# A change to a kernel

A Trainium2 kernel in Tile. Each change is traced through the code before it is run; then its result is given, and at the end why.

## The inputs

From the reference program:

~~~python
kernel_name = 'mk_gnn_ffn_d1_gnn_r16_0bcf02'
def setup_inputs(seed: int=0):
    np.random.seed(seed)
    _w = jnp.asarray
    def _rec_inputs():
        import jax
        import jax.numpy as jnp
        _gk = jax.random.key(seed)
        x = -0.0002117 + 1 * jax.random.normal(jax.random.fold_in(_gk, 1), (6250, 256), jnp.float32)
        _s = jax.random.randint(jax.random.fold_in(_gk, 2), (50000,), 0, 6250, jnp.int32)
        _d = jax.random.randint(jax.random.fold_in(_gk, 3), (50000,), 0, 6250, jnp.int32)
        _loop = jnp.arange(6250, dtype=jnp.int32)
        src = jnp.concatenate([_s, _d, _loop])
        dst = jnp.concatenate([_d, _s, _loop])
        _o = jnp.argsort(dst, stable=True)
        src = src[_o]
        dst = dst[_o]
        return (x, src, dst)
    x, src, dst = _rec_inputs()
    def _L0_gnn_setup():
        import jax, jax.numpy as jnp
        import numpy as np
        N_NODES = 6250
        N_EDGES = 100000
        IN_FEATS = 256
        OUT_FEATS = 256
        key = jax.random.key(seed)
        k1, k2, k3, k4, k5, k6 = jax.random.split(key, 6)
        h = jax.random.normal(k1, (N_NODES, IN_FEATS), dtype=jnp.float32)
        norm = jax.random.uniform(k2, (N_NODES, 1), dtype=jnp.float32)
        W = jax.random.normal(k3, (OUT_FEATS, IN_FEATS), dtype=jnp.float32) * (1.0 / np.sqrt(IN_FEATS))
        b = jax.random.normal(k4, (OUT_FEATS,), dtype=jnp.float32) * 0.01
        src = jax.random.randint(k5, (N_EDGES,), 0, N_NODES, dtype=jnp.int32)
        dst = jax.random.randint(k6, (N_EDGES,), 0, N_NODES, dtype=jnp.int32)
        return {'h': h, 'norm': norm, 'W': W, 'b': b, 'src': src, 'dst': dst}
    _L0_gnn_all = _L0_gnn_setup()
    _L0_gnn_in = {k: v for k, v in _L0_gnn_all.items() if k in ('W', 'b')}
    del _L0_gnn_all
    def _L0_ffn_setup():
        import jax, jax.numpy as jnp
        import numpy as np
        B, S, D, H, E, K = (8, 512, 256, 1024, 8, 2)
        key = jax.random.key(seed)
        ks = jax.random.split(key, 7)
        s_in = 1.0 / np.sqrt(D)
        s_hid = 1.0 / np.sqrt(H)
        return {'x': jax.random.normal(ks[0], (B, S, D), dtype=jnp.float32), 'Wg': jax.random.uniform(ks[1], (E, D), jnp.float32, -s_in, s_in), 'bg': jax.random.uniform(ks[2], (E,), jnp.float32, -s_in, s_in), 'W1': jax.random.uniform(ks[3], (E, H, D), jnp.float32, -s_in, s_in), 'b1': jax.random.uniform(ks[4], (E, H), jnp.float32, -s_in, s_in), 'W2': jax.random.uniform(ks[5], (E, D, H), jnp.float32, -s_hid, s_hid), 'b2': jax.random.uniform(ks[6], (E, D), jnp.float32, -s_hid, s_hid)}
    _L0_ffn_all = _L0_ffn_setup()
    _L0_ffn_in = {k: v for k, v in _L0_ffn_all.items() if k in ('Wg', 'bg', 'W1', 'b1', 'W2', 'b2')}
    del _L0_ffn_all
    return {'x': x, 'src': src, 'dst': dst, 'L0_gnn_W': _L0_gnn_in['W'], 'L0_gnn_b': _L0_gnn_in['b'], 'L0_ffn_Wg': _L0_ffn_in['Wg'], 'L0_ffn_bg': _L0_ffn_in['bg'], 'L0_ffn_W1': _L0_ffn_in['W1'], 'L0_ffn_b1': _L0_ffn_in['b1'], 'L0_ffn_W2': _L0_ffn_in['W2'], 'L0_ffn_b2': _L0_ffn_in['b2']}
~~~

## The kernel

This version passes the check below. Parts that the changes do not touch are left out, as marked.

~~~python
from contextlib import ExitStack
import concourse.bass as bass
import concourse.tile as tile
from concourse import mybir
from concourse._compat import with_exitstack
F32 = mybir.dt.float32
BF16 = mybir.dt.bfloat16
F16 = mybir.dt.float16
I32 = mybir.dt.int32
U32 = mybir.dt.uint32
SP = mybir.EngineType.SP
ACT = mybir.EngineType.Activation
AF = mybir.ActivationFunctionType
OP = mybir.AluOpType
PSUM = bass.MemoryType.PSUM
DRAM = bass.MemoryType.DRAM
P = 128
N = 6250
NT = 49
NP = NT * P
LAST = N - (NT - 1) * P
D = 256
E = 106250
NC = 831
PADS = NC * P - E
NE = 8
H = 1024
HB = H // P
EPS = 1e-5
FT = 256
CAP = 27 * FT
# ... lines 32 to 57 stand in the diff
ANY_HC = 16
ANY_LAG = 8
ANY_STEPS = (2 * N + NE * (FT - 1)) // FT
def ranges():
    found = []
    for c in range(NC):
# ... lines 64 to 66 left out
        lo = next(n for n in range(N) if 17 * (n + 1) + off(n + 1) > c * P)
        hi = max(n for n in range(lo, min(N, lo + 400)) if 17 * n - off(n) <= c * P + P - 1)
        found.append((lo, hi))
    return found
def windows():
    found = []
    for c, (lo, hi) in enumerate(ranges()):
        if not found or hi >= found[-1][0] + P:
            found.append((min(lo // Q * Q, NP - P), []))
        assert found[-1][0] <= lo and hi < found[-1][0] + P
        found[-1][1].append(c)
    assert all(a[0] < b[0] for a, b in zip(found, found[1:])) and found[-1][0] % P == 0
    return found
WINDOWS = windows()
# ... lines 81 to 87 stand in the diff
        t, p = divmod(n0, P)
        n = min({0: 128, 64: 64}.get(p, 32), n1 - n0)
        parts.append((t, p, p + n))
        n0 += n
    return parts
class Shared:
    pass
def root(nc, pool, y, v, shape):
    r = pool.tile(shape, F32, name="rs")
    nc.scalar.activation(r, v, AF.Sqrt)
    nc.vector.reciprocal(y, r)
    s = pool.tile(shape, F32, name="rs2")
    nc.vector.tensor_mul(s, y, y)
    nc.vector.tensor_mul(s, s, v)
    nc.vector.tensor_scalar(s, s, -0.5, 1.5, op0=OP.mult, op1=OP.add)
    nc.vector.tensor_mul(y, y, s)
@with_exitstack
def in_order(ctx: ExitStack, tc: tile.TileContext, g: Shared, srcT, dstT, low):
    nc = tc.nc
    dram = ctx.enter_context(tc.tile_pool(name="fdram", bufs=1, space=DRAM))
    table = dram.tile([NP, 2 * D], F16, name="ftable")
    hq = dram.tile([NE * P, CAP, 2], F32, name="fhq")
    yq = dram.tile([P + USUAL * FT, D], F32, name="fyq")
    keep = ctx.enter_context(tc.tile_pool(name="fkeep", bufs=1))
# ... lines 112 to 115 left out
    below = keep.tile([P, P], BF16, name="below")
    every = keep.tile([P, P], BF16, name="every")
# ... lines 118 to 120 left out
    at = keep.tile([P, NT, 2], F32, name="at")
    bounds = keep.tile([P, NT, 2], F32, name="bounds")
# ... lines 123 to 125 left out
    filled = keep.tile([P, NE], F32, name="filled")
# ... lines 127 to 129 left out
    ordered = keep.tile([P, 2 * P + SLOTS, 2], F32, name="ordered")
    most = keep.tile([P, NE], F32, name="most")
# ... lines 132 to 134 left out
    with (tc.manual_schedule(), tc.tile_pool(name="fdeg", bufs=2) as deg,
          tc.tile_pool(name="fdegp", bufs=1, space=PSUM) as degp):
        dst = deg.tile([P, NC], I32, name="dst", bufs=1)
        nc.sync.dma_start(dst, dstT)
        base = deg.tile([P, NC], I32, name="base", bufs=1)
        nc.scalar.dma_start(base, low)
        for t in range(0, NT, GROUP):
            full = min(GROUP, NT - 1 - t)
# ... lines 143 to 148 left out
        nc.sync.dma_start(gbs, g.gb.to_broadcast([P, D]))
        nc.scalar.dma_start(wg, g.Wg.rearrange("(k p) e -> p k e", p=P))
        nc.scalar.dma_start(bgs, g.bg.to_broadcast([P, NE]))
        nc.gpsimd.iota(g.col_i, pattern=[[1, 2 * P]], base=0, channel_multiplier=0)
        nc.gpsimd.iota(g.jp, pattern=[[1, P]], base=0, channel_multiplier=-1)
        nc.gpsimd.iota(g.pid_i, pattern=[[0, 1]], base=0, channel_multiplier=1)
        nc.vector.memset(g.blank, 0.0)
# ... lines 156 to 162 stand in the diff
        rel = deg.tile([P, NC], I32, name="rel", bufs=1)
        nc.vector.tensor_sub(rel, dst, base)
        part2 = deg.tile([P, NC], I32, name="part2", bufs=1)
        nc.vector.tensor_scalar(part2, rel, 15, None, op0=OP.bitwise_and)
        lo = deg.tile([P, NC], BF16, name="lo", bufs=1)
        nc.scalar.activation(lo, part2, AF.Copy)
        part = deg.tile([P, NC], I32, name="part", bufs=1)
        nc.vector.tensor_scalar(part, rel, 4, None, op0=OP.arith_shift_right)
        hi = deg.tile([P, NC], BF16, name="hi", bufs=1)
        nc.scalar.activation(hi, part, AF.Copy)
        nc.scalar.activation(g.rel, rel, AF.Copy)
# ... lines 174 to 181 stand in the diff
        t0 = 0
        for step, t1 in DONE:
            nc.gpsimd.memset(bounds[:, t0:t1, :], float(P + (step + 1) * FT))
            t0 = t1
        nc.gpsimd.memset(every, 1.0)
        nc.gpsimd.memset(ordered, 0.0)
        nc.gpsimd.memset(most, 0.0)
        for key, held in keeps.items():
# ... lines 190 to 196 stand in the diff
        c16 = deg.tile([16, 2, NT, 8], F16, name="c16", bufs=1)
        cut = deg.tile([P, 2, NT], F32, name="cut", bufs=1)
        def look(n):
            nonlocal seen
# ... lines 201 to 225 stand in the diff
            count = counts.pop(k).rearrange("l (t h) -> l t h", h=8)
            nc.vector.tensor_copy(c16[:, 0, t0:t1, :], count)
            nc.vector.tensor_sub(c16[:, 1, t0:t1, :], count, c16[:, 0, t0:t1, :])
        pds, cols = {}, {}
        def degrees(k0, k1):
            t0, t1 = k0 * GROUP, k1 * GROUP
            pds[k0] = degp.tile([P, t1 - t0], F32, name="pd")
            for h in range(8):
                for i in range(2):
                    nc.tensor.matmul(pds[k0], fold[:, h, :], c16[:, i, t0:t1, h],
                                     start=(h + i == 0), stop=(h + i == 8))
        def moments(k0, k1):
            t0, t1 = k0 * GROUP, k1 * GROUP
            n = t1 - t0
            v = deg.tile([P, 2, n], F32, name="v")
            nc.vector.tensor_scalar(v[:, 1], pds.pop(k0), 1.0, None, op0=OP.max)
            twice = deg.tile([P, n], F32, name="twice")
            nc.vector.tensor_add(twice, st[:, t0:t1, 1], st[:, t0:t1, 4])
            apart = deg.tile([P, n], F32, name="apart")
            nc.vector.tensor_sub(apart, st[:, t0:t1, 1], st[:, t0:t1, 4])
            nc.vector.scalar_tensor_tensor(apart, apart, 0.25, apart, op0=OP.mult, op1=OP.mult)
            nc.vector.tensor_add(v[:, 0], st[:, t0:t1, 2], st[:, t0:t1, 5])
            nc.vector.scalar_tensor_tensor(v[:, 0], v[:, 0], 1.0 / D, apart, op0=OP.mult, op1=OP.add)
            nc.vector.tensor_scalar(v[:, 0], v[:, 0], EPS, None, op0=OP.add)
            r = deg.tile([P, 2, n], F32, name="rs")
            nc.scalar.activation(r, v, AF.Sqrt)
            cols[k0] = twice, v, r
        def columns(k0, k1):
            t0, t1 = k0 * GROUP, k1 * GROUP
            twice, v, r = cols.pop(k0)
            rt = deg.tile([P, 2, t1 - t0], F32, name="rt")
            nc.vector.reciprocal(rt, r)
            nc.vector.scalar_tensor_tensor(r, rt, -0.5, rt, op0=OP.mult, op1=OP.mult)
            nc.vector.tensor_mul(r, r, v)
            nc.vector.scalar_tensor_tensor(rt, r, 1.5, rt, op0=OP.add, op1=OP.mult)
            times, plus = cut[:, 0, t0:t1], cut[:, 1, t0:t1]
            nc.vector.scalar_tensor_tensor(times, rt[:, 0], UP, rt[:, 1], op0=OP.mult, op1=OP.mult)
            nc.vector.scalar_tensor_tensor(twice, twice, 0.5, times, op0=OP.mult, op1=OP.mult)
            nc.vector.scalar_tensor_tensor(plus, rt[:, 1], UP * SHIFT, twice, op0=OP.mult, op1=OP.subtract)
            nc.vector.tensor_scalar(g.norm[:, t0:t1], rt[:, 1], 1.0 / UP, None, op0=OP.mult)
        hf, tab = {}, {}
        def scaled(k):
            hf[k] = deg.tile([P, GROUP, D], F32, name="hf", bufs=3)
            for i in range(GROUP):
                t = k * GROUP + i
                if k >= SHARED and i >= 4:
                    nc.vector.tensor_scalar(hf[k][:, i, :], g.xr[:, t, :], cut[:, 0, t:t + 1], cut[:, 1, t:t + 1],
                                            op0=OP.mult, op1=OP.add)
                else:
                    nc.scalar.activation(hf[k][:, i, :], g.xr[:, t, :], AF.Identity, bias=cut[:, 1, t:t + 1],
                                         scale=cut[:, 0, t:t + 1])
# ... lines 277 to 327 stand in the diff
        nc.vector.tensor_scalar(below, g.jp, 0.0, None, op0=OP.is_gt)
        nc.vector.tensor_scalar(head, g.col_f[:, :NE], float(CAP), None, op0=OP.mult)
        nc.vector.tensor_copy(filled, head)
        nc.vector.tensor_copy(taken, head)
        nc.vector.tensor_scalar(valid, g.pid, float(LAST), None, op0=OP.is_lt)
        nc.vector.tensor_scalar(dump, valid, -float(2 * QR), float(2 * QR), op0=OP.mult, op1=OP.add)
    wts = ctx.enter_context(tc.tile_pool(name="fwts", bufs=3))
    work = ctx.enter_context(tc.tile_pool(name="fwork", bufs=2))
    psp = ctx.enter_context(tc.tile_pool(name="fpsp", bufs=2, space=PSUM))
    rowp = tc.tile_pool(name="frow", bufs=ROWS)
    rows, masks, sums = {}, {}, {}
    h2s, slots, columns_of = {}, {}, {}
# ... lines 340 to 343 left out
    def gather(c):
        rows[c] = rowpool.tile([P, 2 * D], F16, name="rows")
        nc.gpsimd.indirect_dma_start(
            out=rows[c], out_offset=None, in_=table[:, :],
            in_offset=bass.IndirectOffsetOnAxis(ap=g.src[:, c:c + 1], axis=0))
    def mask(c):
        masks[c] = work.tile([P, P], F16, name="mask", bufs=MASKS + 3)
        r = (P - BASE[c] % P) % P
        nc.vector.tensor_scalar(masks[c], g.col_b[:, r:r + P], g.rel[:, c:c + 1], None, op0=OP.is_equal)
    def add_up(c):
        w = WINDOW[c]
        chunks = WINDOWS[w][1]
        if c == chunks[0]:
            sums[w] = psp.tile([P, 2 * D], F32, name="ps")
        nc.tensor.matmul(sums[w], masks.pop(c), rows.pop(c), start=(c == chunks[0]), stop=(c == chunks[-1]))
    def centre():
        part = keep.tile([P, P], F32, name="part")
        nc.vector.memset(part, 1.0 / D)
        pm = psp.tile([P, D], F32, name="pt", bufs=1)
        for k in range(2):
            nc.tensor.matmul(pm, part, gw[:, k, :D], start=(k == 0), stop=(k == 1))
# ... lines 365 to 405 left out
        for step in range(USUAL - SHORT, USUAL):
# ... lines 407 to 427 left out
    def turn_sum(t):
        pt = psp.tile([P, 2, P], F32, name="pt", bufs=1)
# ... lines 430 to 437 left out
        pl = psp.tile([P, D + NE], F32, name="pt", bufs=1)
# ... lines 439 to 441 left out
    def route(t):
# ... lines 443 to 445 left out
        nc.vector.scalar_tensor_tensor(xt, pl[:, :D], g.norm[:, t:t + 1], xt, op0=OP.mult, op1=OP.add)
        score = work.tile([P, NE], F32, name="score")
        nc.vector.scalar_tensor_tensor(score, pl[:, D:], g.norm[:, t:t + 1], xg[:, t, :], op0=OP.mult, op1=OP.add)
        yield
# ... lines 450 to 454 left out
        nc.vector.tensor_scalar(v, mv[:, 1:2], EPS, None, op0=OP.add)
        yield
# ... lines 457 to 459 left out
        nc.vector.tensor_scalar(guess, half, -1.0, float(0x5f3759df), op0=OP.mult, op1=OP.add)
# ... lines 461 to 464 left out
        for i in range(3):
            if i == 1:
                yield
            nc.vector.tensor_scalar(r, rstd, rstd, vh, op0=OP.mult, op1=OP.mult)
            nc.vector.tensor_scalar(rstd, r, 1.5, rstd, op0=OP.add, op1=OP.mult)
        yield
        nc.vector.scalar_tensor_tensor(score, minus, mv[:, 0:1], score, op0=OP.mult, op1=OP.add)
        sc = work.tile([P, NE], F32, name="sc")
        nc.vector.scalar_tensor_tensor(sc, score, rstd, bgs, op0=OP.mult, op1=OP.add)
# ... lines 474 to 476 left out
        nc.vector.max_index(ix, mx, sc)
        ixf = work.tile([P, 2], F32, name="ixf")
        nc.vector.tensor_copy(ixf, ix[:, 0:2])
        yield
        sel = work.tile([P, 2, NE], F32, name="sel")
        for j in range(2):
# ... lines 483 to 491 stand in the diff
            nc.vector.tensor_scalar(front, front, valid, None, op0=OP.mult)
        ex = work.tile([P, 1], F32, name="ex")
        nc.vector.tensor_sub(ex, mx[:, 1:2], mx[:, 0:1])
        nc.scalar.activation(ex, ex, AF.Exp)
        yield
        for _ in range(LATE[t]):
# ... lines 498 to 509 stand in the diff
        nc.vector.reciprocal(pr[:, 0:1], pr[:, 1:2])
        nc.vector.tensor_mul(pr[:, 1:2], ex, pr[:, 0:1])
        col = work.tile([1, 2, NE], I32, name="col")
        nc.vector.tensor_sub(col[:, 0], filled[0:1, :], head[0:1, :])
        columns_of[t] = col
# ... lines 515 to 529 stand in the diff
        slots[t] = work.tile([P, 2 * P], F32, name="slots", bufs=1)
        nc.vector.tensor_scalar(slots[t], g.places, slotf[:, 0:1], None, op0=OP.is_equal)
        nc.vector.scalar_tensor_tensor(slots[t], g.places, slotf[:, 1:2], slots[t], op0=OP.is_equal, op1=OP.add)
        yield
        sort(t)
        yield
        posf = pos[:, t, :]
        for j in range(2):
            nc.vector.scalar_tensor_tensor(scr, sel[:, j], 1.0, place, op0=OP.mult, op1=OP.mult,
                                           accum_out=posf[:, j:j + 1])
        if t == NT - 1:
            nc.vector.tensor_scalar(posf, posf, dump, None, op0=OP.add)
        nc.vector.tensor_scalar(at[:, t, :], posf, float(LATER), None, op0=OP.add)
        if t == NT - 1:
            nc.vector.tensor_scalar(at[:, t, :], at[:, t, :], valid, None, op0=OP.mult)
# ... lines 545 to 547 left out
    def sort(t):
        px = psp.tile([P, 2, 2 * P], F32, name="px", bufs=1)
# ... lines 550 to 552 left out
    def send(t):
        col = columns_of.pop(t)
        why = "a queue never holds more than all nodes, nor a tile more than two rows for each"
        to = nc.values_load_multi_w_load_instructions(
            col[:, 0], engines=(SP,), min_val=0, max_val=CAP - SLOTS, skip_runtime_bounds_check_because=why)[1]
        of = nc.values_load_multi_w_load_instructions(
            col[:, 1], engines=(SP,), min_val=0, max_val=2 * P, skip_runtime_bounds_check_because=why)[1]
        for e in range(NE):
            nc.sync.dma_start(hq[e * P:(e + 1) * P, bass.ds(to[e], SLOTS), :], ordered[:, bass.ds(of[e], SLOTS), :])
# ... lines 562 to 568 stand in the diff
        nc.vector.tensor_sub(left, filled, taken)
        lm = work.tile([P, NE], F32, name="lm")
        nc.vector.max(lm, left)
        li = work.tile([P, NE], U32, name="li")
        nc.vector.max_index(li, lm, left)
        lf = work.tile([P, 1], F32, name="lf")
        nc.vector.tensor_copy(lf, li[:, 0:1])
        yield
        which = work.tile([P, NE], F32, name="which")
        nc.vector.tensor_scalar(which, g.col_f[:, :NE], lf, None, op0=OP.is_equal)
        upto = work.tile([P, NE], F32, name="upto")
        nc.vector.scalar_tensor_tensor(upto, taken, float(n), filled, op0=OP.add, op1=OP.min)
        assert seen == placed
        first = work.tile([P, NE], F32, name="first")
        nc.vector.scalar_tensor_tensor(first, upto, -float(n), head, op0=OP.add, op1=OP.max)
        yield
        of = work.tile([P, 3], F32, name="of")
        scr = work.tile([P, NE], F32, name="scr")
        for i, v in enumerate((first, taken, upto)):
            nc.vector.scalar_tensor_tensor(scr, which, 1.0, v, op0=OP.mult, op1=OP.mult, accum_out=of[:, i:i + 1])
        go = work.tile([P, 2], I32, name="go", bufs=5)
        nc.vector.tensor_scalar(go[:, 0:1], lf, float(P), None, op0=OP.mult)
        nc.vector.scalar_tensor_tensor(go[:, 1:2], lf, -float(CAP), of[:, 0:1], op0=OP.mult, op1=OP.add)
        steps[step] = dict(go=go, known=seen)
        yield
        more = work.tile([P, NE], F32, name="more")
        nc.vector.tensor_sub(more, upto, taken)
        nc.vector.tensor_mul(more, more, which)
        nc.vector.tensor_add(taken, taken, more)
        assert known >= seen
        to = work.tile([P, 1], F32, name="to")
        nc.vector.tensor_scalar(to, of[:, 0:1], -1.0, float(P + step * FT - LATER), op0=OP.mult, op1=OP.add)
        mine = work.tile([P, NT, 2], F32, name="mine")
# ... lines 602 to 607 stand in the diff
        f["w1"] = wts.tile([P, W1C], F32, name="w1")
        nc.sync.dma_start(f["w1"], g.W1[bass.ds(f["we"], P), :])
    def load_rows(step):
        f = steps[step]
        assert sent >= f["known"]
        col = nc.values_load(f["go"][0:1, 1:2], engines=(SP,), min_val=0, max_val=CAP - FT)
        f["xT"] = work.tile([P, FT, 2], F32, name="xT", bufs=4)
        n = rows_of(step)
        nc.sync.dma_start(f["xT"][:, :n, :], hq[bass.ds(f["we"], P), bass.ds(col, n), :])
# ... lines 617 to 620 left out
    def fetch(step):
        for _ in choose(step):
            yield
            if step in steps and "w1" not in steps[step]:
                load_first(step)
        while sent < steps[step]["known"]:
            yield
        load_rows(step)
        load_second(step)
    def up(step, b):
# ... lines 631 to 633 left out
        if b == 0:
            f["hid"] = work.tile([P, HB, FT], F32, name="hid")
        if b % 2 == 0:
            f["ph"] = psp.tile([P, 2, FT], F32, name="ph")
# ... lines 638 to 649 left out
            f["py"] = psp.tile([P, D], F32, name="py")
        for b in (2 * (i % 4), 2 * (i % 4) + 1):
            nc.tensor.matmul(f["py"], f["hid"][:, b, a * P:(a + 1) * P], f["w2"][:, b * D:(b + 1) * D],
                             start=(b == 0), stop=(b == HB - 1))
        if i % 4 == 3:
            y = work.tile([P, D], F32, name="y", bufs=4)
            nc.vector.tensor_add(y, f["py"], f["w2"][:, HB * D:])
# ... lines 657 to 663 left out
    def plan_at(s, fn, *args):
        tasks.setdefault(s, []).append((fn, args))
    def run(parts):
        for _ in parts:
            pass
    def in_parts(s, fn, *args):
        def part(s):
            if next(parts, True) is None:
                tasks.setdefault(s + 1, []).insert(0, (part, (s + 1,)))
        parts = fn(*args)
        plan_at(s, part, s)
    earliest = {}
    for t in range(NT):
        s = FINAL[t] + 1
        plan_at(s + 4, turn_sum, t)
        plan_at(s + 7, linear, t)
        in_parts(s + 8, route, t)
        s += LATE[t]
        for i, step in enumerate(k for k, tile in enumerate(FOLLOWS) if tile == t):
            in_parts(s + 17 + 4 * i, fetch, step)
# ... lines 684 to 691 left out
    plan_at(30, clear_results)
    chosen = loaded1 = loaded2 = len(FOLLOWS)
    all_sent = FINAL[NT - 1] + 1 + 22
    cur = 0
    done = 0
    def results(t0, t1, bound):
# ... lines 698 to 704 stand in the diff
        free_order(r, [w for step, w in writes if step > upto], "rows of later steps aren't read")
        reads.append(r)
        return t, j, yb
    def add_in(t, j, yb):
        nc.vector.scalar_tensor_tensor(g.xr[:, t, :], yb, prob[:, t, j:j + 1], g.xr[:, t, :],
                                       op0=OP.mult, op1=OP.add)
    def store(t0, t1, engine=None):
        engine = engine or nc.scalar
        full = min(t1, NT - 1)
        if full > t0:
            engine.dma_start(g.out[t0 * P:full * P, :].rearrange("(t p) d -> p t d", p=P), g.xr[:, t0:full, :])
        if t1 == NT:
            engine.dma_start(g.out[(NT - 1) * P:N, :], g.xr[:LAST, NT - 1, :])
    def next_piece(s):
        nonlocal cur, done
        step = done
        if step >= USUAL or "xT" not in steps.get(step, {}) or s < earliest.get(step, 0):
# ... lines 722 to 727 left out
        if cur == HB + 4 * rows_of(step) // P:
            done += 1
            cur = 0
    with tc.manual_schedule():
        with rowp as rowpool:
# ... lines 733 to 736 left out
            for s in range(NC):
                if s + AHEAD < NC:
                    gather(s + AHEAD)
                if s + MASKS < NC:
                    mask(s + MASKS)
                add_up(s)
                for fn, args in tasks.pop(s, []):
                    fn(*args)
                next_piece(s)
                if s % 4 == 0 and earliest.get(done + 1, NC) <= s:
                    next_piece(s)
        with tc.tile_pool(name="ftail", bufs=2) as pool:
# ... lines 749 to 754 stand in the diff
            def take():
                nonlocal got, stored
                t, j, yb = pend.pop(0)[1]
                add_in(t, j, yb)
                got += 1
# ... lines 760 to 765 stand in the diff
                if s > all_sent:
# ... lines 767 to 772 stand in the diff
                    if loaded1 < min(chosen, done + (cur >= HB) + 3):
                        load_first(loaded1)
                        load_rows(loaded1)
                        loaded1 += 1
                was = done
# ... lines 778 to 809 stand in the diff
            for t, j, yb in last:
                add_in(t, j, yb)
                if j:
                    store(t, t + 1, nc.sync if t % 2 else nc.scalar)
@with_exitstack
def any_order(ctx: ExitStack, tc: tile.TileContext, g: Shared, dstT):
    nc = tc.nc
    consts = ctx.enter_context(tc.tile_pool(name="aconsts", bufs=1))
    src, xr, norm = g.src, g.xr, g.norm
    gW, gb, Wg, bg, W1, W2, out = g.gW, g.gb, g.Wg, g.bg, g.W1, g.W2, g.out
    dram = ctx.enter_context(tc.tile_pool(name="adram", bufs=1, space=DRAM))
    table = dram.tile([NP, D], F32, name="table")
    hq = dram.tile([QR + P, D], F32, name="hq")
    yq = dram.tile([ANY_STEPS * FT, D], F32, name="yq")
    sums = [dram.tile([NP + P, D], F32, name=f"sums{k}") for k in range(COPIES)]
    dst = consts.tile([P, NC], I32, name="dst")
    nc.sync.dma_start(dst, dstT)
    for t in range(0, NT, GROUP):
        full = min(GROUP, NT - 1 - t)
# ... lines 829 to 831 left out
    jp = consts.tile([P, P], I32, name="jp")
    nc.gpsimd.iota(jp, pattern=[[1, P]], base=0, channel_multiplier=-1)
    col_i = consts.tile([P, P], I32, name="col_i")
    nc.gpsimd.iota(col_i, pattern=[[1, P]], base=0, channel_multiplier=0)
    spare_i = consts.tile([P, 1], I32, name="spare_i")
    nc.gpsimd.iota(spare_i, pattern=[[0, 1]], base=NP, channel_multiplier=1)
    ident = consts.tile([P, P], F32, name="ident")
    nc.vector.tensor_scalar(ident, jp, 0.0, None, op0=OP.is_equal)
    before = consts.tile([P, P], F32, name="before")
    nc.vector.tensor_scalar(before, jp, 0.0, None, op0=OP.is_lt)
    col_f = consts.tile([P, P], F32, name="col_f")
    nc.vector.tensor_copy(col_f, col_i)
    col_b = consts.tile([P, P], BF16, name="col_b")
    nc.vector.tensor_copy(col_b, col_i)
    spare = consts.tile([P, 1], F32, name="spare")
    nc.vector.tensor_copy(spare, spare_i)
    below = consts.tile([P, P], BF16, name="below")
    nc.vector.tensor_scalar(below, jp, 0.0, None, op0=OP.is_gt)
    every = consts.tile([P, P], BF16, name="every")
    nc.vector.memset(every, 1.0)
    ones = consts.tile([1, P], F32, name="ones")
# ... lines 853 to 879 left out
    with (tc.tile_pool(name="adeg", bufs=2) as deg, tc.tile_pool(name="alin", bufs=2) as lin,
          tc.tile_pool(name="adegp", bufs=1, space=PSUM) as degp,
          tc.tile_pool(name="alinp", bufs=2, space=PSUM) as linp):
        zero = deg.tile([P, 10, D], F32, name="zero", bufs=1)
# ... lines 884 to 887 left out
        part = deg.tile([P, NC], I32, name="part", bufs=1)
        hi = deg.tile([P, NC], BF16, name="hi", bufs=1)
        nc.vector.tensor_scalar(part, dst, 7, None, op0=OP.arith_shift_right)
        nc.vector.tensor_copy(hi, part)
        part2 = deg.tile([P, NC], I32, name="part2", bufs=1)
        lo = deg.tile([P, NC], BF16, name="lo", bufs=1)
        nc.vector.tensor_scalar(part2, dst, P - 1, None, op0=OP.bitwise_and)
        nc.vector.tensor_copy(lo, part2)
        count = degp.tile([P, NT], F32, name="count")
        for c0 in range(0, NC, ANY_HC):
            n = min(ANY_HC, NC - c0)
            ol = deg.tile([P, ANY_HC, P], BF16, name="ol")
            nc.vector.tensor_tensor(ol[:, :n, :], col_b[:, None, :].to_broadcast([P, n, P]),
                                    lo[:, c0:c0 + n].unsqueeze(2).to_broadcast([P, n, P]), op=OP.is_equal)
            oh = deg.tile([P, ANY_HC, NT], BF16, name="oh")
# ... lines 903 to 907 left out
        nc.vector.tensor_scalar(degs, count, 1.0, None, op0=OP.max)
        rsqrt(deg, norm, degs, [P, NT])
        for t0 in range(0, NT, 7):
            mv, rstd = layernorm_stats(lin, range(t0, t0 + 7), 7)
            y = lin.tile([P, 7, D], F32, name="y")
            for i in range(7):
                h = normalise(lin, t0 + i, i, mv, rstd)
                pt = linp.tile([P, 2, P], F32, name="pt")
# ... lines 916 to 919 left out
                py = linp.tile([P, D], F32, name="py")
# ... lines 921 to 925 left out
    with (tc.tile_pool(name="aedge", bufs=4) as edge,
          tc.tile_pool(name="aedgep", bufs=3, space=PSUM) as edgep):
        dstf = edge.tile([P, NC], F32, name="dstf", bufs=1)
        nc.vector.tensor_copy(dstf, dst)
        rows, same, index = {}, {}, {}
# ... lines 931 to 935 left out
        def compare(c0, n):
# ... lines 937 to 941 left out
            scr = edge.tile([P, P], F32, name="scr")
# ... lines 943 to 947 left out
            first = edge.tile([P, 4], F32, name="first")
# ... lines 949 to 976 left out
    keep = ctx.enter_context(tc.tile_pool(name="akeep", bufs=1))
    work = ctx.enter_context(tc.tile_pool(name="awork", bufs=2))
    ffnp = ctx.enter_context(tc.tile_pool(name="affnp", bufs=2, space=PSUM))
# ... lines 980 to 987 left out
    filled = keep.tile([P, NE], F32, name="filled")
# ... lines 989 to 998 left out
    blank = keep.tile([P, 2 * FT // P, D], F32, name="blank")
# ... lines 1000 to 1006 left out
    def mix(tiles):
# ... lines 1008 to 1023 left out
        for i, t in enumerate(tiles):
            nc.vector.tensor_scalar(h2[:, i, :], xr[:, t, :], mv[:, i, 0:1], rstd[:, i:i + 1],
                                    op0=OP.subtract, op1=OP.mult)
            pt = ffnp.tile([P, 2, P], F32, name="pt")
# ... lines 1028 to 1031 left out
            pg = ffnp.tile([P, NE], F32, name="pt")
# ... lines 1033 to 1049 left out
        sel = work.tile([P, 2, n, NE], F32, name="sel")
# ... lines 1051 to 1055 left out
        both = work.tile([P, n, NE], BF16, name="both")
        nc.vector.tensor_add(both, sel[:, 0], sel[:, 1])
        pp = ffnp.tile([P, 2, n, NE], F32, name="pt")
        nc.tensor.matmul(pp[:, 0], below, both, start=True, stop=True)
        nc.tensor.matmul(pp[:, 1], every, both, start=True, stop=True)
        place = work.tile([P, n, NE], F32, name="place")
# ... lines 1062 to 1065 left out
        scr = work.tile([P, NE], F32, name="scr")
# ... lines 1067 to 1074 left out
        part = work.tile([P, n, 2], I32, name="part")
# ... lines 1076 to 1087 left out
    def choose(step):
# ... lines 1089 to 1099 left out
        scr = work.tile([P, NE], F32, name="scr")
        nc.vector.scalar_tensor_tensor(scr, which, 1.0, taken, op0=OP.mult, op1=OP.mult, accum_out=rowf)
        nc.vector.scalar_tensor_tensor(taken, which, float(FT), taken, op0=OP.mult, op1=OP.add)
# ... lines 1103 to 1141 left out
            py = ffnp.tile([P, D], F32, name="py")
# ... lines 1143 to 1150 left out
    done = started = 0
    def advance(upto):
        nonlocal pending, done, started
        while done < upto:
            while started < min(upto, done + 2):
                fetched.append(fetch(started))
                started += 1
            f = fetched.pop(0)
            hid = up(*f)
            if pending is not None:
                down(*pending)
            pending = (*f, hid)
            done += 1
    for k, tiles in enumerate(groups):
# ... lines 1165 to 1167 left out
        advance(min(ANY_STEPS, max(0, tiles[-1] + 1 - ANY_LAG)) if k + 1 < len(groups) else ANY_STEPS)
    down(*pending)
    nc.vector.tensor_add(within, within, start)
    for k, tiles in enumerate(groups):
        for t in tiles:
            for j in range(2):
                yb = work.tile([P, D], F32, name="yb", bufs=6)
                ixs = work.tile([P, 1], I32, name="ixs", bufs=4)
                nc.vector.tensor_copy(ixs, within[:, t, j:j + 1])
                nc.gpsimd.indirect_dma_start(
                    out=yb, out_offset=None, in_=yq[:, :],
                    in_offset=bass.IndirectOffsetOnAxis(ap=ixs, axis=0))
                nc.vector.scalar_tensor_tensor(xr[:, t, :], yb, prob[:, t, j:j + 1], xr[:, t, :],
                                               op0=OP.mult, op1=OP.add)
        t0, t1 = tiles[0], tiles[-1] + 1
        full = min(t1, NT - 1)
        if full > t0:
            nc.sync.dma_start(out[t0 * P:full * P, :].rearrange("(t p) d -> p t d", p=P), xr[:, t0:full, :])
        if t1 == NT:
            nc.sync.dma_start(out[(NT - 1) * P:N, :], xr[:LAST, NT - 1, :])
@with_exitstack
def gnn_ffn(ctx: ExitStack, tc: tile.TileContext, x, srcT, dstT, low, gW, gb, Wg, bg, W1, W2, out):
# ... lines 1190 to 1192 left out
    consts = ctx.enter_context(tc.tile_pool(name="consts", bufs=1))
    g.rel = consts.tile([P, NC], F32, name="rel")
    g.src = consts.tile([P, NC], I32, name="src")
    g.jp = consts.tile([P, P], I32, name="jp")
    g.col_i = consts.tile([P, 2 * P], I32, name="col_i")
    g.pid_i = consts.tile([P, 1], I32, name="pid_i")
    g.ident = consts.tile([P, P], F32, name="ident")
    g.col_b = consts.tile([P, 2 * P], BF16, name="col_b")
    g.col_f = consts.tile([P, NT], F32, name="col_f")
# ... lines 1202 to 1208 stand in the diff
    g.outside = consts.tile([P, 1], F32, name="outside")
    g.bad = consts.tile([1, 1], I32, name="bad")
    in_order(tc, g, srcT, dstT, low)
    with tc.If(nc.values_load(g.bad[0:1, 0:1], min_val=0, max_val=1) == 1):
        any_order(tc, g, dstT)
def kernel(x, src, dst, L0_gnn_W, L0_gnn_b, L0_ffn_Wg, L0_ffn_bg, L0_ffn_W1, L0_ffn_b1, L0_ffn_W2, L0_ffn_b2):
# ... lines 1215 to 1217 left out
    def edges(v, pad):
        return np.ascontiguousarray(np.concatenate([np.asarray(v), pad]).reshape(NC, P).T)
    pad_src = np.zeros(PADS, np.int32)
    pad_dst = np.arange(NP + P - PADS, NP + P, dtype=np.int32)
    arrays = {
# ... lines 1223 to 1225 left out
        "low": np.ascontiguousarray(np.tile(np.asarray(BASE, np.int32)[None, :], (P, 1))),
# ... lines 1227 to 1230 left out
        "W1": np.ascontiguousarray(np.concatenate([
            np.asarray(L0_ffn_W1).transpose(0, 2, 1).reshape(NE, 2, P, H).transpose(0, 2, 1, 3).reshape(NE * P, 2 * H),
            np.asarray(L0_ffn_b1).reshape(NE, HB, P).transpose(0, 2, 1).reshape(NE * P, HB)], axis=1)),
        "W2": np.ascontiguousarray(np.concatenate([
            np.asarray(L0_ffn_W2).transpose(0, 2, 1).reshape(NE, HB, P, D).transpose(0, 2, 1, 3).reshape(NE * P, HB * D),
            np.repeat(np.asarray(L0_ffn_b2), P, axis=0)], axis=1)),
    }
    nc = bacc.Bacc("TRN2", target_bir_lowering=False, num_devices=1)
    args = [nc.dram_tensor(f"in_{n}", a.shape, mybir.dt.from_np(a.dtype), kind="ExternalInput").ap()
            for n, a in arrays.items()]
    args.append(nc.dram_tensor("out", (N, D), F32, kind="ExternalOutput").ap())
# ... lines 1242 to 1245 left out
~~~

## The check

Each version is built for the chip and then run in the instruction-level simulator with its race detector on. The run must end, and the outputs must be finite and agree with the reference within bounds. A version can fail by a data race, a semaphore race, a deadlock, NaN or inf, wrong values, a read of memory that it has not written, or a refusal by the build. The simulator fills memory that was never written with NaN and refuses most reads of bytes that still belong to an earlier tile. Tile gives a tile its slot at its first write; tiles of one tag take their slots in the order in which the code first writes them, while other ready work may be reordered; a deadlock over slots is found when the kernel is built. The race detector takes semaphore waits and drains, with what follows from them, as order. Queue order serves between TensorE's matmuls and transposes, except in the row-tile case below; on another engine it does not order a compute instruction's write after an earlier compute instruction's read, whatever the distance. It also counts as data races, when nothing orders them, two engines on one PSUM bank and 32-partition quadrant, reads included; two matmuls from different row tiles of one tiling mode into one bank and quadrant; and two Pool instructions in which different Q7 cores both read or both write the same 16 partitions, the cores being counted from each operand's start partition. A wait on an engine's compute instruction covers its earlier compute instructions. Most reads of SBUF or PSUM bytes last written under another tensor's name are refused, padding included.

## Change 1, to the kernel above

~~~diff
--- before.py
+++ after.py
@@ -32,26 +32,24 @@
 QR = NE * CAP
 SLOTS = 64
 FIRST_STEP = 3
-EXTRA = (42, 44, 46)
+EXTRA = (19,)
 FOLLOWS = [t for t in range(FIRST_STEP, NT) for _ in range(1 + (t in EXTRA))]
-USUAL = len(FOLLOWS) + 7
-SHORT = 4
+USUAL = len(FOLLOWS) + 9
+SHORT = 5
 W1C = 2 * H + HB
 W2C = HB * D + D
 Q = 32
 SPREAD = 4.0
 AHEAD = 6
 UP = 2.0 ** 11
+WAITING = 20
 MASKS = 6
 ROWS = 24
-HC = 64
 GROUP = 7
-SETS = ((0, 1), (1, 3), (3, 5), (5, 7))
 SHARED = 3
-APART = 5
 SHIFT = 1.0 / 16
-DONE = ((40, 29), (42, 33), (43, 34), (44, 35), (45, 36), (46, 38), (47, 39), (48, 40), (49, 41), (50, 42),
-        (51, 44), (52, 45), (53, 46), (54, 47), (USUAL - 1, NT))
+DONE = ((40, 31), (42, 33), (44, 34), (45, 35), (46, 37), (47, 38), (48, 39), (49, 40), (50, 42), (51, 43),
+        (52, 44), (53, 45), (54, 46), (USUAL - 1, NT))
 LATER = 1 << 17
 COPIES = 3
 ANY_AHEAD = 12
@@ -81,7 +79,8 @@
 WINDOW = [w for w, (n0, chunks) in enumerate(WINDOWS) for c in chunks]
 BASE = [WINDOWS[w][0] for w in WINDOW]
 FINAL = [max(chunks[-1] for n0, chunks in WINDOWS if n0 < (t + 1) * P) for t in range(NT)]
-LATE = [(3 if FINAL[t + 1] - FINAL[t] == 9 else 2) if t < NT - 2 else 0 for t in range(NT)]
+LATE = [next(n for n in (2, 0, 1, 3) if not 7 + n <= FINAL[t + 1] - FINAL[t] <= 12 + n) if t < NT - 1 else 0
+        for t in range(NT)]
 def pieces(n0, n1):
     parts = []
     while n0 < n1:
@@ -156,7 +155,6 @@
         wrapped = deg.tile([P, 2 * P], I32, name="wrapped", bufs=1)
         nc.vector.tensor_scalar(wrapped, g.col_i, P - 1, None, op0=OP.bitwise_and)
         nc.vector.tensor_copy(g.col_b, wrapped)
-        nc.vector.tensor_copy(g.sixteen, g.col_b[:, :16].unsqueeze(2).to_broadcast([P, 16, HC]))
         for h in range(8):
             nc.vector.tensor_scalar(g.fold[:, h, :], g.jp[0:16, :], float(16 * h), None, op0=OP.is_equal)
         nc.vector.tensor_copy(g.col_f, g.col_i[:, :NT])
@@ -174,8 +172,8 @@
         zero = deg.tile([P, FT * D // P], F32, name="zero", bufs=1)
         nc.gpsimd.memset(zero, 0.0)
         for e in range(NE):
-            nc.gpsimd.dma_start(hq[e * P:(e + 1) * P, 0:FT, :].rearrange("p n k -> p (n k)"), zero)
-        nc.gpsimd.dma_start(yq[0:P, :], zero[:, :D])
+            nc.sync.dma_start(hq[e * P:(e + 1) * P, 0:FT, :].rearrange("p n k -> p (n k)"), zero)
+        nc.sync.dma_start(yq[0:P, :], zero[:, :D])
         nc.gpsimd.memset(zeros, 0.0)
         nc.gpsimd.memset(pos, -1.0)
         nc.gpsimd.memset(at, float(LATER))
@@ -190,7 +188,7 @@
             nc.gpsimd.memset(held, 1.0)
             for t, p0, p1 in pieces(key[0], key[0] + key[1]):
                 nc.gpsimd.memset(held[p0:p1, :], 0.0)
-        sixteen, blank, fold = g.sixteen, g.blank, g.fold
+        blank, fold = g.blank, g.fold
         st = deg.tile([P, NT, 6], F32, name="st", bufs=1)
         seen = 0
         counts = {}
@@ -201,25 +199,25 @@
             for t in range(seen, min(seen + n, NT)):
                 nc.vector.bn_stats(st[:, t, :], g.xr[:, t, :])
             seen = min(seen + n, NT)
-        def tally(c0, n):
-            ol = deg.tile([P, 16, HC], BF16, name="ol")
-            nc.vector.tensor_tensor(ol[:, :, :n], sixteen[:, :, :n],
-                                    lo[:, None, c0:c0 + n].to_broadcast([P, 16, n]), op=OP.is_equal)
-            oh = deg.tile([P, 8, HC], BF16, name="oh")
-            nc.vector.tensor_tensor(oh[:, :, :n], sixteen[:, :8, :n],
-                                    hi[:, None, c0:c0 + n].to_broadcast([P, 8, n]), op=OP.is_equal)
-            for i in range(n):
-                first = BASE[c0 + i] // 16
+        ol = deg.tile([P, 16, NC], BF16, name="ol", bufs=1)
+        oh = deg.tile([P, 8, NC], BF16, name="oh", bufs=1)
+        def ones(c0, c1):
+            for v, part in ((ol, lo), (oh, hi)):
+                for i in range(v.shape[1]):
+                    nc.vector.tensor_scalar(v[:, i, c0:c1], part[:, c0:c1], float(i), None, op0=OP.is_equal)
+        def tally(c0, c1):
+            for c in range(c0, c1):
+                first = BASE[c] // 16
                 u = first
                 while u < first + 8:
                     k = u // (GROUP * 8)
                     v = min(first + 8, (k + 1) * GROUP * 8)
                     if k not in counts:
-                        counts[k] = degp.tile([16, GROUP * 8], F32, name="count", bufs=2)
+                        counts[k] = degp.tile([16, GROUP * 8], F32, name="count", bufs=3)
                         nc.tensor.matmul(counts[k], blank[:, 0:16], blank, start=True, stop=False)
                     nc.tensor.matmul(counts[k][:, u - k * GROUP * 8:v - k * GROUP * 8],
-                                     ol[:, :, i], oh[:, u - first:v - first, i],
-                                     start=False, stop=(c0 + i == FINAL[k * GROUP + GROUP - 1]))
+                                     ol[:, :, c], oh[:, u - first:v - first, c],
+                                     start=False, stop=(c == FINAL[k * GROUP + GROUP - 1]))
                     u = v
         def counted(k):
             t0, t1 = k * GROUP, (k + 1) * GROUP
@@ -277,51 +275,57 @@
             tab[k] = deg.tile([P, GROUP, 2 * D], F16, name="tab", bufs=3)
             nc.scalar.activation(tab[k][:, :, 0:D], hf[k], AF.Copy)
         def rest(k, a=0, b=GROUP):
-            engine = nc.gpsimd if k < APART else nc.vector
-            engine.tensor_sub(tab[k][:, a:b, D:2 * D], hf[k][:, a:b, :], tab[k][:, a:b, 0:D])
+            nc.vector.tensor_sub(tab[k][:, a:b, D:2 * D], hf[k][:, a:b, :], tab[k][:, a:b, 0:D])
         def stored(k, a=0, b=GROUP):
             nc.sync.dma_start(table[(k * GROUP + a) * P:(k * GROUP + b) * P, :].rearrange("(t p) d -> p t d", p=P),
                               tab[k][:, a:b, :])
-        todo = []
-        tallied = 0
-        sets = list(SETS)
-        waiting = []
-        def next_set():
-            k0, k1 = sets.pop(0)
+        def last_parts(k, parts=((0, GROUP),)):
+            for a, b in parts:
+                rest(k, a, b)
+                stored(k, a, b)
+        def fold_counts(k0, k1):
+            for k in range(k0, k1):
+                counted(k)
             degrees(k0, k1)
-            at_once = 1 if not sets else len(todo)
-            todo[at_once:at_once] = [lambda: moments(k0, k1), lambda: columns(k0, k1)]
-            for k in range(k0, k1):
-                todo.append(lambda k=k: advance(k))
-        def advance(k):
-            scaled(k)
-            if waiting:
-                j = waiting.pop(0)
-                rest(j)
-                stored(j)
-            waiting.append(k)
-        for c0 in range(0, NC, HC):
-            tally(c0, min(HC, NC - c0))
-            if todo:
-                todo.pop(0)()
-            look(7 if c0 == 0 else 4)
-            if todo and len(todo) > 3:
-                todo.pop(0)()
-            while FINAL[tallied * GROUP + GROUP - 1] < c0:
-                counted(tallied)
-                tallied += 1
-                if tallied == sets[0][1]:
-                    next_set()
-        while sets:
-            counted(tallied)
-            tallied += 1
-            if tallied == sets[0][1]:
-                next_set()
-        while todo:
-            todo.pop(0)()
-        for a, b in ((0, 4), (4, GROUP)):
-            rest(waiting[0], a, b)
-            stored(waiting[0], a, b)
+        ones(0, 256)
+        look(7)
+        ones(256, NC)
+        tally(0, 256)
+        fold_counts(0, 1)
+        moments(0, 1)
+        look(4)
+        columns(0, 1)
+        scaled(0)
+        tally(256, 460)
+        look(10)
+        fold_counts(1, 3)
+        moments(1, 3)
+        look(4)
+        columns(1, 3)
+        scaled(1)
+        scaled(2)
+        last_parts(0)
+        tally(460, 730)
+        look(10)
+        fold_counts(3, 5)
+        last_parts(1)
+        moments(3, 5)
+        look(7)
+        columns(3, 5)
+        scaled(3)
+        scaled(4)
+        tally(730, NC)
+        last_parts(2)
+        look(7)
+        fold_counts(5, 7)
+        moments(5, 7)
+        columns(5, 7)
+        scaled(5)
+        last_parts(3)
+        scaled(6)
+        last_parts(4)
+        last_parts(5)
+        last_parts(6, ((0, 4), (4, GROUP)))
         nc.vector.tensor_scalar(g.ident, g.jp, 0.0, None, op0=OP.is_equal)
         nc.vector.tensor_copy(g.pid, g.pid_i)
         nc.vector.tensor_copy(g.places, g.col_i)
@@ -483,9 +487,9 @@
             nc.vector.tensor_scalar(sel[:, j], g.col_f[:, :NE], ixf[:, j:j + 1], None, op0=OP.is_equal)
         if t == NT - 1:
             nc.vector.tensor_scalar(sel, sel, valid, None, op0=OP.mult)
-        both = work.tile([P, NE], BF16, name="both")
-        nc.vector.tensor_add(both, sel[:, 0], sel[:, 1])
-        front = work.tile([P, NE], BF16, name="front")
+        both = work.tile([P, 2, NE], BF16, name="both")
+        nc.vector.tensor_add(both[:, 0], sel[:, 0], sel[:, 1])
+        front = both[:, 1]
         nc.vector.tensor_scalar(front, g.col_f[:, :NE], ixf[:, 0:1], None, op0=OP.is_gt)
         nc.vector.scalar_tensor_tensor(front, g.col_f[:, :NE], ixf[:, 1:2], front, op0=OP.is_gt, op1=OP.add)
         if t == NT - 1:
@@ -498,12 +502,9 @@
             yield
         h2s[t] = work.tile([P, D], F32, name="h2", bufs=3)
         nc.vector.tensor_scalar(h2s[t], xt, mv[:, 0:1], rstd, op0=OP.subtract, op1=OP.mult)
-        pp = psp.tile([P, 4, NE], F32, name="pt", bufs=1)
-        nc.tensor.matmul(pp[:, 0], below, both, start=True, stop=True)
-        nc.tensor.matmul(pp[:, 1], below, both, start=True, stop=False)
-        nc.tensor.matmul(pp[:, 1], every, front, start=False, stop=True)
-        nc.tensor.matmul(pp[:, 2], every, both, start=True, stop=True)
-        nc.tensor.matmul(pp[:, 3], every, front, start=True, stop=True)
+        pp = psp.tile([P, 3, NE], F32, name="pt", bufs=1)
+        nc.tensor.matmul(pp[:, 0], below, both[:, 0], start=True, stop=True)
+        nc.tensor.matmul(pp[:, 1:3], every, both, start=True, stop=True)
         yield
         pr = prob[:, t, :]
         nc.vector.tensor_scalar(pr[:, 1:2], ex, 1.0, None, op0=OP.add)
@@ -515,15 +516,18 @@
         yield
         place = work.tile([P, NE], F32, name="place")
         nc.vector.tensor_add(place, pp[:, 0], filled)
-        nc.vector.tensor_add(filled, pp[:, 2], filled)
-        nc.vector.tensor_max(most, pp[:, 2], most)
+        local = work.tile([P, NE], F32, name="local")
+        nc.vector.tensor_sub(local, pp[:, 2], filled)
+        nc.vector.tensor_add(local, local, place)
+        nc.vector.tensor_add(filled, pp[:, 1], filled)
+        nc.vector.tensor_max(most, pp[:, 1], most)
         placed += 1
         scr = work.tile([P, NE], F32, name="scr")
         slotf = work.tile([P, 2], F32, name="slotf")
         for j in range(2):
-            nc.vector.scalar_tensor_tensor(scr, sel[:, j], 1.0, pp[:, 1], op0=OP.mult, op1=OP.mult,
+            nc.vector.scalar_tensor_tensor(scr, sel[:, j], 1.0, local, op0=OP.mult, op1=OP.mult,
                                            accum_out=slotf[:, j:j + 1])
-        nc.vector.tensor_copy(col[:, 1], pp[0:1, 3])
+        nc.vector.tensor_copy(col[:, 1], pp[0:1, 2])
         if t == NT - 1:
             nc.vector.tensor_scalar(slotf, slotf, dump, None, op0=OP.add)
         yield
@@ -562,7 +566,9 @@
     steps = {}
     def rows_of(step):
         return P if USUAL - SHORT <= step < USUAL else FT
+    sought = 0
     def choose(step):
+        nonlocal sought
         n = rows_of(step)
         seen = placed
         left = work.tile([P, NE], F32, name="left")
@@ -602,6 +608,8 @@
         nc.vector.tensor_scalar(mine, pos, of[:, 1:2], None, op0=OP.is_ge)
         nc.vector.scalar_tensor_tensor(mine, pos, of[:, 2:3], mine, op0=OP.is_lt, op1=OP.mult)
         nc.vector.scalar_tensor_tensor(at, mine, to, at, op0=OP.mult, op1=OP.add)
+        assert sought == step
+        sought += 1
     def load_first(step):
         f = steps[step]
         f["we"] = nc.values_load(f["go"][0:1, 0:1], engines=(SP,), min_val=0, max_val=(NE - 1) * P)
@@ -698,7 +706,7 @@
         nc.vector.scalar_tensor_tensor(rowat[:, t0:t1, :], at[:, t0:t1, :], bound, at[:, t0:t1, :],
                                        op0=OP.is_lt, op1=OP.mult)
     def read_back(pool, where, t, j, upto=USUAL - 1):
-        yb = pool.tile([P, D], F32, name="yb", bufs=12)
+        yb = pool.tile([P, D], F32, name="yb", bufs=WAITING)
         r = nc.gpsimd.indirect_dma_start(
             out=yb, out_offset=None, in_=yq[0:P + (upto + 1) * FT, :],
             in_offset=bass.IndirectOffsetOnAxis(ap=where[:, t, j:j + 1], axis=0))
@@ -749,6 +757,7 @@
             s = NC
             pend = []
             plan = list(DONE)
+            found = list(DONE)
             got = asked = allowed = stored = 0
             latest = 0
             since = {}
@@ -760,6 +769,30 @@
                 if got == 2 * stored + 11:
                     store(stored, stored + 4, nc.gpsimd)
                     stored += 4
+            def find():
+                while found and sought > found[0][0]:
+                    step, t1 = found.pop(0)
+                    results(DONE[-len(found) - 2][1] if len(found) + 1 < len(DONE) else 0, t1,
+                            float(P + (step + 1) * FT))
+            def flag():
+                late = work.tile([P, NT, 2], F32, name="late", bufs=1)
+                missed = work.tile([P, 2], F32, name="missed")
+                nc.vector.tensor_tensor(late, at, bounds, op=OP.is_ge)
+                nc.vector.tensor_reduce(missed[:, 0:1], late, op=OP.add, axis=mybir.AxisListType.XY)
+                nc.vector.tensor_reduce(missed[:, 1:2], most, op=OP.max, axis=mybir.AxisListType.X)
+                nc.vector.tensor_scalar(missed[:, 1:2], missed[:, 1:2], float(SLOTS), None, op0=OP.is_gt)
+                nc.vector.tensor_add(missed[:, 0:1], missed[:, 0:1], missed[:, 1:2])
+                nc.vector.tensor_add(missed[:, 0:1], missed[:, 0:1], g.outside)
+                ones = work.tile([P, 1], F32, name="ones")
+                nc.vector.memset(ones, 1.0)
+                for _ in range(8):
+                    yield
+                pm = psp.tile([1, 1], F32, name="pt", bufs=1)
+                nc.tensor.matmul(pm, missed[:, 0:1], ones, start=True, stop=True)
+                for _ in range(4):
+                    yield
+                nc.vector.tensor_scalar(g.bad, pm, 1.0, None, op0=OP.min)
+            flagged = None
             while done < USUAL or tasks or len(plan) > 1 or asked < 2 * allowed or pend:
                 for fn, args in tasks.pop(s, []):
                     fn(*args)
@@ -767,6 +800,9 @@
                     if chosen < min(USUAL, done + 4):
                         run(choose(chosen))
                         chosen += 1
+                    elif chosen == USUAL and flagged is None:
+                        flagged = True
+                        in_parts(s + 1, flag)
                     if loaded2 < min(loaded1, done + 3):
                         load_second(loaded2)
                         loaded2 += 1
@@ -778,32 +814,16 @@
                 next_piece(s)
                 if done > was:
                     since[was] = s
-                if len(plan) > 1 and done > plan[0][0] and s >= since.get(plan[0][0], 0) + 6 \
+                find()
+                if len(plan) > 1 and done > plan[0][0] and s >= since.get(plan[0][0], 0) + 4 \
                         and asked == 2 * allowed:
-                    step, t1 = plan.pop(0)
-                    results(allowed, t1, float(P + (step + 1) * FT))
-                    allowed = t1
-                    latest = step
+                    latest, allowed = plan.pop(0)
                 if asked < 2 * allowed and s % (4 if s > all_sent else 2):
                     pend.append((s, read_back(pool, rowat, asked // 2, asked % 2, latest)))
                     asked += 1
-                if pend and (done == USUAL or len(pend) > 10 or s >= pend[0][0] + 8):
+                if pend and (done == USUAL or len(pend) == WAITING - 1 or s >= pend[0][0] + 14):
                     take()
                 s += 1
-            results(allowed, NT, float(P + USUAL * FT))
-            late = work.tile([P, NT, 2], F32, name="late", bufs=1)
-            missed = work.tile([P, 2], F32, name="missed")
-            nc.vector.tensor_tensor(late, at, bounds, op=OP.is_ge)
-            nc.vector.tensor_reduce(missed[:, 0:1], late, op=OP.add, axis=mybir.AxisListType.XY)
-            nc.vector.tensor_reduce(missed[:, 1:2], most, op=OP.max, axis=mybir.AxisListType.X)
-            nc.vector.tensor_scalar(missed[:, 1:2], missed[:, 1:2], float(SLOTS), None, op0=OP.is_gt)
-            nc.vector.tensor_add(missed[:, 0:1], missed[:, 0:1], missed[:, 1:2])
-            nc.vector.tensor_add(missed[:, 0:1], missed[:, 0:1], g.outside)
-            ones = work.tile([P, 1], F32, name="ones")
-            nc.vector.memset(ones, 1.0)
-            pm = psp.tile([1, 1], F32, name="pt", bufs=1)
-            nc.tensor.matmul(pm, missed[:, 0:1], ones, start=True, stop=True)
-            nc.vector.tensor_scalar(g.bad, pm, 1.0, None, op0=OP.min)
             last = [read_back(pool, rowat, t, j) for t in range(allowed, NT) for j in range(2)]
             if stored < allowed:
                 store(stored, allowed, nc.sync)
@@ -1202,7 +1222,6 @@
     g.pid = consts.tile([P, 1], F32, name="pid")
     g.norm = consts.tile([P, NT], F32, name="norm")
     g.xr = consts.tile([P, NT, D], F32, name="xr")
-    g.sixteen = consts.tile([P, 16, HC], BF16, name="sixteen")
     g.blank = consts.tile([P, GROUP * 8], BF16, name="blank")
     g.fold = consts.tile([16, 8, P], F16, name="fold")
     g.places = consts.tile([P, 2 * P], F32, name="places")
~~~

### Trace

1. The diff, in order.
 - Constants: `EXTRA`, `USUAL`, `SHORT`, `DONE`; `WAITING = 20` is added, `HC`/`SETS`/`APART` go.
 - `LATE` gets a search over 2, 0, 1, 3.
 - `g.sixteen` is removed.
 - Zeroing of `hq` and `yq` moves from the gpsimd to the sync queue.
 - Degree counting: `ol` [P,16,NC] and `oh` [P,8,NC], `ones`, and PSUM tag "count" with 3 slots.
 - The `todo` scheduler becomes a straight list; `rest` is always on VectorE.
 - Routing: `both` [P,2,NE], `pp` [P,3,NE], new `local`.
 - `choose` counts `sought`.
 - Tail: `find`, `flag`, and "yb" with 20 slots.

2. Constants. `FOLLOWS` has 46 + 1 = 47 entries, so `USUAL` = 56; before it was 49 + 7 = 56. `yq` keeps its size. Steps 51 to 55 now have 128 rows. `DONE` has 14 entries, the last (55, 49). Rows that miss their step have `at >= bounds`, which sets `g.bad` and runs `any_order`. A tighter plan therefore costs time rather than values.

3. Does `LATE` always find a value? A difference of 9 fails for 2, 0 and 1 and takes 3; 13 takes 0; 17 takes 2. Differences 10 to 12 would fail all four, and `next` would raise. Windows start at multiples of 32, so differences sit near 4.25 chunks times a count: about 8.5, 12.75, 17. A 12 is not excluded by hand, because `off` is left out. This stays a residual risk.

4. `bn_stats` coverage. The `look` calls accumulate to 7, 11, 21, 25, 35, 42, 49. `moments(0,1)` needs 7, `(1,3)` needs 21, `(3,5)` needs 35 and `(5,7)` needs 49. Each is met exactly, so no unwritten `st` is read.

5. Counting. `ones(0,256)` and `ones(256,NC)` write every column of `ol` and `oh` that `tally` reads. `lo` lies in 0..15, `hi` in 0..7 for an in-range edge, so the one-hot values equal the old ones. Group k covers nodes 896k to 896k+895; its last chunk is `FINAL[7k+6]`, roughly 125 for k=0, 246 for 1, 368 for 2, 484 for 3, 603 for 4. The tallies end at 256, 460, 730 and 831, so every `counted(k)` follows its `stop=True` matmul.

6. Are three "count" slots enough? `tally(0,256)` opens k = 0, 1, 2. After `counted(0)`, `tally(256,460)` opens 3; k=4 needs a base above 3456, near chunk 465, so it stays closed. `counted(1)` and `counted(2)` free two slots. `tally(460,730)` opens 4 and 5, and near chunk 705 a base above 5248 opens k=6. At that point 3, 4 and 5 are held, and `counted(3)` stands later in the text. The first write of k=6 waits on k=3's readers in `counted(3)`.

7. Is that wait a cycle? `counted(3)` is a VectorE copy and a VectorE subtraction that both read k=3, whose last matmul is near chunk 484, earlier on TensorE. VectorE instructions ahead of it include `look`, `counted(1)`, `counted(2)`, `moments(1,3)`, `columns(1,3)` and `last_parts`, none of which needs a matmul past chunk 460. The Trainium skill's architecture page says each engine has its own instruction stream and they run in parallel. TensorE may stall at chunk 705 while VectorE reaches `counted(3)` and frees the slot. The chain closes without a cycle, provided scheduling lets VectorE go on past the blocked TensorE write; a strict single list under `manual_schedule` would turn it into a build deadlock. This is the main doubt.

8. `hf` and `tab`, three slots each: `scaled(3)` follows `last_parts(0)`, `scaled(4)` follows `last_parts(1)`, `scaled(5)` follows `last_parts(2)`, `scaled(6)` follows `last_parts(3)`. "pd" is single: `moments` reads each before the next `degrees`. These lifetimes close in text order.

9. Space. `ol` is 16·831·2 = 26592 bytes and `oh` 13296, against about 6 KiB of old ring plus `sixteen`'s 2 KiB. Named neighbours are `xr` 50176, `hf` 21504, `tab` 21504 and five int32 arrays near 16.6 KB; with `lo`, `hi`, `rel` and `src` they come to roughly 160 KB. Weight pools open later. Left-out tiles are small where their shapes are printed. In the tail "yb" is 20 KiB, where `frow` (24 slots of 1 KiB) has closed.

10. Zeroing on sync reads `zero` after a gpsimd memset, a tracked tile dependency. `send`'s later writes to `hq` overlap the same DRAM tile and are likewise tracked.

11. Routing. `pp[:, 1:3]` is [P,2,8] and `both` is [P,2,8], so shapes agree. Does the second `start=True` harm `pp[:,0]`? The PSUM page of the Trainium skill says `first_mm` clears bits, not data, and nothing accumulates afterwards. `local` = pp2 − filled + (pp0 + filled) = pp0 + pp2, the old `below·both + every·front`; small integers are exact in fp32. `filled` is updated only after `place` and `local` use it. Each VectorE instruction has one PSUM tensor input. `col[:,1]` takes `pp[0:1,2]`, the front total as before.

12. `assert sought == step`: `choose` has three yields and runs in four parts. Fetch starts are four apart for the extra tile 19, so they abut without overlap. Other tiles are separated by the `FINAL` differences.

13. `find`: after popping index i, `len(found)` = 13 − i, and `DONE[-(13-i)-2]` is `DONE[i-1]`; for i = 0 the guard gives 0. Trips: i=0 writes `rowat` 0:31, i=1 writes 31:33, i=13 writes 46:49. `plan` needs `done > step`, hence `choose(step)` has run, and `find()` stands just above. So `rowat` is written before `read_back`. The last six reads come after `sought` = 56.

14. Could a `rowat` entry go stale? `at` for a row chosen up to the step is final. Later choices have offsets at or above the bound, give 0 there, and `flag` catches them against the same `bounds`.

15. `flag` runs once `chosen == USUAL`, after all `at` updates. Its parts sit in `tasks`, which keeps the loop alive until `g.bad` is written. Its "pt" tile is single, released by earlier readers. Its `ones` is local to that function, so it does not collide with the counting helper.

16. "yb": `take` runs at 19 pending, below 20 slots, and the six final tiles come after `pend` is empty. `add_in` still reads each before reuse.

17. Weighing: no data race, unwritten read or wrong index was found. The riskiest new access is the k=6 "count" write, closed by the independent VectorE path to `counted(3)`. A slot deadlock at build is the first alternative, the `LATE` search the second. The forecast is a pass, with real doubt.

Verdict before the run: it passes the check (chance of passing: 62 in 100).

### Result

The version passed the check. It also gave the right result on a Trainium2 chip.

## Why change 1 passed

A near version deadlocked:

~~~text
DeadlockException: Deadlock detected!
Tile hf_1470 (needed by I-1475, InstTensorScalarPtr from kernel.py::270) is waiting for a slot of tag 'hf' (without tag= or offset=, a tile's tag is its name) of pool 'fdeg' (bufs=3); all of that tag's slots are held by hf_1288, hf_1298, hf_1460.
If the tiles on a line above must be live at the same time, raise bufs= for their tag or give some of them another tag.
  line 1261, in kernel: with tile.TileContext(nc) as tc:
~~~

From that version to this one:

~~~diff
--- before.py
+++ after.py
@@ -322,6 +322,6 @@
         columns(5, 7)
         scaled(5)
+        last_parts(3)
         scaled(6)
-        last_parts(3)
         last_parts(4)
         last_parts(5)
~~~

The place most easily broken is the ring behind `hf[k] = deg.tile([P, GROUP, D], F32, name="hf", bufs=3)`. After `scaled(5)`, tiles 3, 4 and 5 fill it.

Tile 3's last reader is the VectorE `nc.vector.tensor_sub(tab[k][:, a:b, D:2 * D], ...)` inside `last_parts(3)`. `scaled(6)` itself has VectorE writes into its new tile: for `k >= SHARED and i >= 4` it uses `nc.vector.tensor_scalar`. In this version `last_parts(3)` stands before `scaled(6)`, so the releasing read precedes the waiting writes on VectorE.

The near version had the two lines swapped. Its message says `hf_1470`, needed by an InstTensorScalarPtr, waits for a slot of tag 'hf' held by `hf_1288`, `hf_1298` and `hf_1460`. The swapped lines are all that differs from the passing version, so these are groups 3, 4 and 5, with 6 waiting. The release lay behind the blocked write on the same engine, inside `tc.manual_schedule()`.

The rule comes from the message and the code: under `tc.manual_schedule()`, a write into a tile that has no slot yet, whether or not it is the tile's first (here `scaled(6)` writes rows 0 to 3 on ScalarE before its VectorE writes), must not precede, on its engine, the last read that frees the slot. The "count" ring differs. Its k=6 matmul waits on TensorE, while `counted(3)` runs on VectorE and can go on; the passing build shows this.

The trace in hindsight. Step 8 decided it: "`scaled(6)` follows `last_parts(3)`" is the very order the near version lacked. The step does not say that the waiting write and the releasing read share VectorE, which is what makes the swap fatal. Step 17 ranked the "count" wait of step 7 above it. The pass settles step 7's doubt: a TensorE first write may stand ahead in the text of the VectorE read that frees its slot. It also settles step 3, since the build found a `LATE` value for every tile. Steps 3 and 6 rested on the left-out `off`; step 9 on left-out tiles.

To carry over. When a hand-scheduled list is reordered under `manual_schedule`, for each ring count the live tiles at every new tile and, where they already fill its slots, check that the last use of at least one of those tiles does not stand, on its engine, behind any write into the new tile, the first or a later one. A release on another engine can still come in time, as the "count" ring here shows.
